# A decoder layer with windowed attention, cross attention and gated experts

A Trainium2 kernel in raw Bass, and a series of changes to it. Each change is traced through the code, then its result is given.

The kernel runs the batches as one unrolled first pass, a hardware loop and an unrolled tail, and each engine follows a list of work sorted by position; window 1 holds the late work of the previous batch. The tensor engine makes the projections (`slot`), the scores, the transposes (`turn`) and the value products. The scalar engine takes exponentials and copies high parts, the vector engine takes row maxima, reciprocals and low parts, and the Pool engine finishes the rotary sums, normalises probabilities and runs the layer norms. From the second batch on, most scores are three products of high and low parts of queries and keys. Semaphore counts order every hand-over, and several semaphores are seeded so that the first waits pass.

## The inputs

The reference program's inputs, by name, type and shape:

~~~text
x: float32 [4, 256, 256]
ctx_1024: float32 [4, 256, 128]
L0_attn_q_kernel: float32 [256, 2048]
L0_attn_k_kernel: float32 [256, 512]
L0_attn_v_kernel: float32 [256, 512]
L0_attn_out_kernel: float32 [2048, 256]
L0_xattn_Wq: float32 [128, 128]
L0_xattn_bq: float32 [128]
L0_xattn_Wk: float32 [128, 128]
L0_xattn_bk: float32 [128]
L0_ffn_shared_w1: float32 [2, 256, 176]
L0_ffn_shared_b1: float32 [2, 176]
L0_ffn_shared_w2: float32 [2, 176, 256]
L0_ffn_shared_b2: float32 [2, 256]
L0_ffn_routed_w1: float32 [16, 256, 176]
L0_ffn_routed_b1: float32 [16, 176]
L0_ffn_routed_w2: float32 [16, 176, 256]
L0_ffn_routed_b2: float32 [16, 256]
L0_ffn_centroids: float32 [16, 256]
L0_ffn_bias: float32 [16]
~~~

## The kernel

This version passes the check below. Parts that the changes do not touch are left out, as marked.

~~~python
from contextlib import ExitStack
import itertools
import numpy as np
import concourse.bass as bass
from concourse import mybir
F32 = mybir.dt.float32
F32R = mybir.dt.float32r
ALU = mybir.AluOpType
ACT = mybir.ActivationFunctionType
AX = mybir.AxisListType
P = 128
B, T, C = 4, 256, 256
KC = C // P
TT = T // P
NT = B * TT
H, HK, D = 16, 4, 128
G = H // HK
W = 128
SCALE = float(1.0 / np.sqrt(D))
MASKED = -1e30
CX = 128
CROSS = 2 * D + 64
NS, NR, KR, FF = 2, 16, 4, 176
NE = NS + NR
F = NE * FF
NC = -(-F // P)
LAST = F - (NC - 1) * P
UNGATED = NS * FF // P
TOP = NC - 1
UP_COLS = LAST + NR
DOWN_ROWS = LAST + NR + NS
NI = 2 * NC
AFTER = 3
EPS = 1e-5
THETA = 10000.0
N = B * T
HALF = 512
NEVER = -3e38
FAR = 3e38
I32 = mybir.dt.int32
RSQRT_BITS = 0x5F3759DF
NEWTON = 3
NEWTON_STEPS = 2 + 3 * NEWTON
SLOT_AT = {"q0": -1.5, "k0": -1.25, "q1": -0.75, "q2": -0.5, "q3": 1.75,
           "k1": 2.75, "q4": 4.75, "v1": 5.5, "v0": 6.5, "q5": 7.25, "q6": 7.75, "q7": 11,
           "n": 25.5, "m0": 26.5, "m1": 26.75, "y": 29.35}
WINDOW = -2.5
def in_window(at):
    w = int((at - WINDOW) // H)
    return w, at - H * w
SLOTS = sorted(SLOT_AT, key=lambda s: in_window(SLOT_AT[s])[1])
NSLOT = len(SLOTS)
LATE = [s for s in SLOTS if in_window(SLOT_AT[s])[0] == 1]
FILLS = [(turn, s) for turn in range(B + 1) for s in SLOTS if (turn if s in LATE else turn < B)]
ROPES = [s for s in SLOTS if s[0] in "kq"]
NROPE = len(ROPES)
HALVED = [s for s in ROPES if s != "q7"]
SPLITS = [s for s in SLOTS if s[0] == "v"]
NSPLIT = len(SPLITS)
LAST_M = [s for s in SLOTS if s[0] == "m"][-1]
LAST_V = [s for s in SLOTS if s[0] == "v"][-1]
RING = 2
AHEAD = RING
WORK_AT = {
    "pe": {"score": 0, "slot": 0, "turn": 3, "values0": 7.25, "values1": 9, "out0": 9.25,
           "out1": 11},
    "act": {"next x": 11.6, "slot": 0, "high": 1.2, "exp": 0.74, "probs_hi": 3, "heads_hi0": 7.25, "heads_hi1": 9.25,
            "normed 1": 25.2, "normed 2": 28.95},
    "dve": {"slot": 0, "top": -0.5, "recip": 0.74, "probs_lo": 3, "heads_lo0": 7.25, "heads_lo1": 9,
            "residual": 22.75, "moments 1": 23, "moments 2": 26.75},
    "pool": {"next x": 11.7, "slot": 0, "low": 0.35, "normalise": 0.5, "norm 1": 22.75, "norm 2": 26.75, "keep": 28.75},
}
LATER = {"act": {"y": -0.05}, "dve": {"n": -0.5, "m0": -0.75, "m1": -0.25, "y": -0.25}}
PIECE_NAMES = ["q0", "k", "q1", "q2", "v", "q3", "o0", "o1", "o2", "o3"]
PIECE_AT = dict(zip(PIECE_NAMES, (-2.1, -2.05, -2.0, 2.2, 2.3, 5.4, 6.6, 8.1, 10.1, 12.1)))
ONCE_AT = {
    "pe": {"cross 0": -2.6, "cross 1": -2.4, "energy 0": -2.3, "energy 1": -2.25,
           "attT 0": 1.1, "energy 2": 2.2, "attT 1": 2.6, "energy 3": 3.3, "attT 2": 6.0, "attT 3": 6.9},
    "act": {"cross 0": -2.6, "x": -2.5, "cross 1": -2.4, "e_exp 0": -0.98, "e_exp 1": -0.4, "attT 0": 1.3,
            "attT 1": 2.75, "e_exp 2": 3.1, "e_exp 3": 4.1, "attT 2": 6.2, "attT 3": 7.1},
    "dve": {"cross 0": -2.6, "cross 1": -2.4, "e_top 0": -1.3, "e_top 1": -0.9, "e_rsum 0": -0.85, "e_rsum 1": 0.55,
            "e_top 2": 2.6, "e_rsum 2": 3.3, "e_top 3": 3.55, "e_rsum 3": 4.3},
    "pool": {"x": -2.45, "e_norm 0": -0.85, "e_norm 1": 0.6, "e_norm 2": 3.3, "e_norm 3": 4.4},
}
def window_order(engine):
    events = []
    for work, lag in WORK_AT[engine].items():
        if work in ("high", "low"):
            events += [(SLOT_AT[s] + lag, work, s) for s in HALVED]
        elif work == "slot":
            events += [(SLOT_AT[s] + lag + LATER.get(engine, {}).get(s, 0), work, s) for s in SLOTS if engine != "pool" or s in ROPES]
        elif work in ("residual", "keep") or " " in work:
            events.append((lag, work, 0))
        elif work[-1] in "01":
            events += [(G * g + lag, work, g) for g in range(HK)]
        else:
            events += [(h + lag, work, h) for h in range(H)]
    turns = [(in_window(at)[1], in_window(at)[0], work, of) for at, work, of in events]
    assert all(window in (0, 1) for _, window, _, _ in turns), engine
    turns += [(at, "once", name, 0) for name, at in ONCE_AT[engine].items()]
    if engine in ("act", "dve"):
        turns += [(PIECE_AT[name], "once", "piece", PIECE_NAMES.index(name)) for name in PIECE_NAMES]
    return [(window, work, of) for _, window, work, of in sorted(turns, key=lambda e: e[0])]
def take_turn(engine, b, windows, doers):
    for window, work, of in window_order(engine):
        if window not in windows:
            continue
        if window == "once":
            doers["once"](work, of)
        else:
            doers[work](b - window, of)
def slot_count(b, s):
    turn = b + (s in LATE)
    if isinstance(turn, int):
        return FILLS.index((turn, s)) + 1
    return NSLOT * turn - len(LATE) + SLOTS.index(s) + 1
def freed_count(b, s):
    turn, n = b + (s in LATE), SLOTS.index(s)
    if isinstance(turn, int):
        before = [i for i, (_, other) in enumerate(FILLS[:slot_count(b, s) - 1]) if (n - SLOTS.index(other)) % 2 == 0]
        return before[-1] + 1 if before else 0
    return NSLOT * turn - len(LATE) + n - 1
def rope_count(b, s):
    return NROPE * b + ROPES.index(s) + 1
def halved_count(b, s):
    return len(HALVED) * b + HALVED.index(s) + 1
def split_count(b, s):
    return NSPLIT * b + SPLITS.index(s) + 1
def head_count(b, h):
    return H * b + h + 1 + AHEAD
def place(engine, name):
    return ORDER[engine].index(name) + 1
def pv_count(b, g, blk):
    return 2 * HK * b + 2 * g + blk + 2
def half_of(i):
    return divmod(i, NC)
def rows_of(i):
    return LAST if i % NC == TOP else P
def up_cols(c):
    return UP_COLS if c == TOP else P
def down_rows(c):
    return DOWN_ROWS if c == TOP else P
def is_top(i):
    return i % NC == TOP
def nth_up(i):
    return i - i // NC
def step_of(u):
    return u + u // (NC - 1)
NU = 2 * (NC - 1)
def split_place(c):
    return 1 if c == TOP else c + 2
def gate_count(i):
    h, c = half_of(i)
    return h * (NC - UNGATED) + c - UNGATED + 1
# ... lines 155 to 163 left out
def down_count(i):
    return i + 1 - (i >= NC)
NORM_TILES = ((0, 4), (4, 6), (6, 7), (7, 8))
NORM_ORDER = [("stats", 0), ("var", 0), ("shift", 0), ("stats", 1), ("var", 1), ("stats", 2), ("shift", 1),
              ("var", 2), ("stats", 3), ("var", 3), ("shift", 2), ("shift", 3)]
STORED_BY_ACT = 6
BY_DVE = (0, 1, 7)
BY_ACT = (2, 3, 4, 5, 6)
def final_count(work, g):
    count = 0
    for w, n in NORM_ORDER:
        a, z = NORM_TILES[n]
        count += {"stats": z - a, "var": z - a, "shift": 2 if n < len(NORM_TILES) - 1 else 1}[w]
        if (w, n) == (work, g):
            return count
def gates_loaded(i):
    return 16 * sum(len(gate_parts(j)) for j in range(i % 3, i + 1, 3) if j % NC >= UNGATED)
# ... lines 181 to 188 left out
def window_mask():
    p, j = np.arange(W)[:, None], np.arange(2 * W)[None, :]
    return np.where((j >= p) & (j <= p + W), np.float32(0), np.float32(MASKED)).astype(np.float32)
def decoder_layer(nc, x, xt, cross_0, cross_1, pieces, w1, w2, small, tables_c, ident_c, out, gates_d):
    es = ExitStack()
    with es:
        def sb(name, shape, dt=F32, where=es):
            return where.enter_context(nc.sbuf_tensor(name, shape, dt))
        def sem(name):
            return es.enter_context(nc.semaphore(name))
        bank = [es.enter_context(nc.psum_tensor(f"bank{i}", [P, HALF], F32)) for i in range(8)]
# ... lines 200 to 225 left out
        HT = NT // 2
        SC = NR + 4
# ... lines 228 to 290 left out
        EARLY = 9
# ... lines 292 to 302 left out
        GATE_ROWS = slice(LAST, LAST + NR + NS)
# ... lines 304 to 337 left out
        def heads4(t, j):
            return t[:, :, j * HALF:(j + 1) * HALF]
# ... lines 340 to 343 left out
        PIECES = [by_name[name] for name in PIECE_NAMES]
        def piece_low(e, name):
            e.wait_ge(w_lo, PIECE_NAMES.index(name) + 1)
        def stage_view(n):
            return stage[:, n % 4, :].rearrange("p (k n) -> p k n", k=PIECES[n][2])
        def place_of(c):
            n = split_place(c) - 1
            return (w_early, n) if n < EARLY else (w_late, n - EARLY)
        def w1_hi(c, k):
            t, at = place_of(c)
            return t[:, at, k * P:k * P + up_cols(c)]
        def w1_hi_both(c):
            t, at = place_of(c)
            return t[:, at, 0:KC * P].rearrange("p (k f) -> p k f", k=KC)[:, :, 0:up_cols(c)]
        def w2_hi(c):
            t, at = place_of(c)
            return t[0:down_rows(c), at, KC * P:KC * P + C]
        def w1_part(w, c, k=None):
            cols = slice(c * P, c * P + up_cols(c))
            return w[:, :, cols] if k is None else w[:, k, cols]
        def w2_part(w, c):
            return w[0:down_rows(c), c, :]
        W_CHUNKS = ((0, UNGATED), (UNGATED, 8), (8, 16), (16, TOP), (TOP, NC))
        def w_group(c):
            return [g for g, (a, z) in enumerate(W_CHUNKS) if a <= c < z][0]
# ... lines 369 to 372 left out
        Y_PLACE = [(6, 0), (6, 1), (7, 0), (7, 1), (0, 0), (0, 1), (1, 0), (5, 0)]
        def y_tile(t):
            b, half = Y_PLACE[t]
            return bank[b][:, half * C:(half + 1) * C]
        def starts_bank(t):
            return Y_PLACE[t][1] == 0
        def second_queries(j):
            return queryT[:, j % 4, :, W:2 * W]
        def hid_of(i):
            h, c = half_of(i)
            return top_hid[h][0:DOWN_ROWS, :] if c == TOP else hid[:, nth_up(i) % 2, :]
        def is_last(b, g, blk):
            return isinstance(b, int) and b == B - 1 and g == HK - 1 and blk == 1
        def pv_of(b, g, blk):
            return prob_bank[1] if is_last(b, g, blk) else pv_bank
        E_BANK = [6, 7, 6, 7]
# ... lines 389 to 391 left out
        def _(sp):
# ... lines 393 to 405 left out
            def load_next_x(b):
                sp.wait_ge(x_done, b + 1)
                sp.dma_start(xraw[:].rearrange("p k t -> p (k t)"),
                             xt[bass.ds(b + 1, 1)].rearrange("a p n -> p (a n)")).then_inc(ld_xt, 16)
# ... lines 410 to 421 left out
            def store_gates(h):
                sp.wait_ge(gatesT_done, h + 1)
                sp.dma_start(gates_d[h], top_hid[h][LAST:LAST + NR, :]).then_inc(gates_out, 16)
                sp.wait_ge(gates_out, 16 * (h + 1))
            def load_gates(i):
                for expert, a, z in gate_parts(i):
                    sp.dma_start(gate_rows[a:z, i % 3, :],
                                 gates_d[i // NC, expert:expert + 1, :].broadcast_to((z - a, HALF))).then_inc(ld_gates[i % 3], 16)
            def store_x(t):
                if t in BY_DVE:
                    sp.wait_ge(x3_by_dve, BY_DVE.index(t) + 1)
                else:
                    sp.wait_ge(x3_by_act, BY_ACT.index(t) + 1)
                sp.dma_start(out_v[:, t, :], res[:, t, :]).then_inc(stored, 16)
            store_gates(0)
# ... lines 437 to 455 left out
        def _(e):
            def keep_busy(n):
                for _ in range(n):
                    nc.tensor.matmul(bank[2][:], idle_rows[:, 0:P], idle_rows[:, 0:HALF], start=True, stop=True)
            def three(o, sh, sl, mh, ml, first, last, **kw):
                nc.tensor.matmul(o, sh, mh, start=first, stop=False, **kw)
                nc.tensor.matmul(o, sh, ml, start=False, stop=False, **kw)
                return nc.tensor.matmul(o, sl, mh, start=False, stop=last, **kw)
# ... lines 464 to 473 left out
            def turn_logits(h):
                e.wait_ge(logits_out, h + 1)
                rows = slice(LAST, LAST + NR)
                for t in range(HT):
                    mm = nc.tensor.transpose(logits[:, t * NR:(t + 1) * NR], top_hid[h][rows, t * P:(t + 1) * P],
                                             ident[rows, rows])
                mm.then_inc(routed, 1)
            def turn_gates(h):
                e.wait_ge(gates_done, h + 1)
                for t in range(HT):
                    own = gates[:, h, t * (NR + NS):t * (NR + NS) + DOWN_ROWS]
                    mm = nc.tensor.transpose(gates_bank[0:DOWN_ROWS, t * P:(t + 1) * P], own, ident[:])
                mm.then_inc(gates_turned, 1)
# ... lines 487 to 522 left out
            def down_pair(i, u):
                return down_tiles(i, (2 * u, 2 * u + 1))
            def down_tiles(i, tiles):
# ... lines 526 to 533 left out
                return mm
            def slot(b, s):
                n, kind, j = SLOTS.index(s), s[0], int(s[1:] or 0)
                o = proj_bank[n % 2]
# ... lines 538 to 557 left out
                else:
                    wh, wl = (wk_hi, wk_lo) if kind == "k" else (wq_hi, wq_lo)
                    piece_low(e, "k" if kind == "k" else f"q{j // 2}")
                    e.wait_ge(x_done, b + 1)
                    for a in range(2):
# ... lines 563 to 566 left out
                mm.then_inc(projected, 1)
            def score(b, h):
                s = h // 2
                needed = max((f"q{s}", f"k{h // 8}"), key=ROPES.index)
                e.wait_ge(rope_add, rope_count(b, needed))
                e.wait_ge(score_read, head_count(b, h - 2))
                q = queryT[:, s % 4, h % 2, :]
                o = score_bank[h % 2]
                nc.tensor.matmul(o[:, 0:W], q[:, 0:W], keyT[:, h // G, 0:W], start=True, stop=True)
                if h >= H - 2 or isinstance(b, int) and b == 0:
                    mm = nc.tensor.matmul(o[:, W:3 * W], q[:, W:2 * W], keyT[:, h // G, :], start=True, stop=True)
                else:
                    e.wait_ge(low_done, halved_count(b, needed))
                    mm = three(o[:, W:3 * W], q_hi[:, s % 4, h % 2, :], q_lo[:, s % 4, h % 2, :],
                               k_hi[h // 8][:, h // G % 2, :], k_lo[h // 8][:, h // G % 2, :], True, True)
                mm.then_inc(scored, 1)
            def turn(b, h):
                if isinstance(b, int) and b == 0 and h == 0:
                    e.wait_ge(ld_ident, 16)
                e.wait_ge(norm_done, head_count(b, h))
                e.wait_ge(pT_done, head_count(b, h - 2))
                for k in range(3):
# ... lines 589 to 591 left out
            def values(b, g, blk):
                e.wait_ge(pT_done, head_count(b, G * g + G - 1))
                e.wait_ge(emptied, slot_count(b, LAST_V))
                if isinstance(b, int) and b == 0 and g == 0 and blk == 0:
                    after("act", "attT 2")
                if not is_last(b, g, blk):
# ... lines 598 to 623 left out
            def step(mm, name):
                assert ORDER["pe"][n[0]] == name, (ORDER["pe"][n[0]], name)
                n[0] += 1
                mm.then_inc(pe, 1)
            def after(engine, name):
                e.wait_ge({'act': act, 'dve': dve}[engine], place(engine, name))
            def once(work, of):
                if work[:-2] == "cross":
                    h = int(work[-1])
# ... lines 633 to 651 left out
                else:
# ... lines 653 to 658 left out
                            mm = nc.tensor.transpose(bank[E_BANK[c]][:, k * T + t * P:k * T + (t + 1) * P],
                                                     e_exp[:, c, t, k * P:(k + 1) * P], ident[:])
                    step(mm, work)
            doers = {"slot": slot, "score": score, "turn": turn, "once": once,
                     "values0": lambda b, g: values(b, g, 0), "values1": lambda b, g: values(b, g, 1),
                     "out0": lambda b, g: project_out(b, g, 0), "out1": lambda b, g: project_out(b, g, 1)}
            e.wait_ge(idle_set, 1)
            keep_busy(1)
            take_turn("pe", 0, (0, "once"), doers)
            piece_low(e, "o3")
            with e.Fori(1, B) as b:
                take_turn("pe", b, (0, 1), doers)
            z = B - 1
            score(z, 14)
            score(z, 15)
            turn(z, 11)
            up_top(0)
            turn(z, 12)
            values(z, 2, 0)
# ... lines 678 to 716 left out
        def _(e):
            def piece(n):
                e.wait_ge(ld_stage[n % 4], 16 * (n // 4 + 1))
                nc.scalar.copy(PIECES[n][0], stage_view(n)).then_inc(w_hi, 1)
            def split(c):
                if c == TOP:
                    e.wait_ge(rope_add, NROPE * B)
                    e.wait_ge(projected, max(slot_count(B - 1, s) for s in SLOTS if s[0] in "kqv"))
                if split_place(c) - 1 == EARLY:
                    e.wait_ge(pv_done, pv_count(B - 1, HK - 1, 1))
                g = w_group(c)
                e.wait_ge(ld_w[g], 32)
                nc.scalar.copy(w1_hi_both(c), w1_part(w1_raw, c)).then_inc(w1_hi_done, 1)
                nc.scalar.copy(w2_hi(c), w2_part(w2_raw, c)).then_inc(w2_hi_done, 1)
            def relu(i):
                u = nth_up(i)
# ... lines 733 to 737 left out
            def top_out(h):
                e.wait_ge(top_up_done, h + 1)
                nc.scalar.copy(top_hid[h][LAST:UP_COLS, :], top_bank[h][LAST:UP_COLS, :]).then_inc(logits_out, 1)
                nc.scalar.activation(top_hid[h][0:LAST, :], top_bank[h][0:LAST, :], ACT.Relu,
                                     bias=b1_cols[0:LAST, TOP:NC]).then_inc(top_relu_done, 1)
            def hid_high(i):
# ... lines 744 to 751 left out
                if i >= 3:
                    e.wait_ge(y_done, down_count(i - 3))
                nc.scalar.copy(hid_hi[0:down_rows(c), i % 3, :], hid_of(i)).then_inc(hid_hi_done, 1)
            def score_exp(h):
                e.wait_ge(routed, h + 1)
                nc.scalar.activation(sig[:].rearrange("p t r -> p (t r)"), logits, ACT.Exp, scale=-1.0).then_inc(score_exp_done, 1)
            def final_std(g):
                a, o = NORM_TILES[g]
                e.wait_ge(eps_set, 1)
                e.wait_ge(final, final_count("var", g))
                nc.scalar.activation(ln_std[:, a:o], ln_mv[:, a:o, 1:2].rearrange("p t a -> p (t a)"), ACT.Sqrt,
                                     bias=ln_eps[:, 0:1]).then_inc(std_done, 1)
            def final_scale(g, tiles):
                e.wait_ge(final, final_count("shift", g))
                for t in tiles:
                    if t in BY_ACT:
                        nc.scalar.activation(res[:, t, :], y_tile(t), ACT.Identity, bias=ln_shift[:, t:t + 1],
                                             scale=ln_rstd[:, t:t + 1]).then_inc(x3_by_act, 1)
            def split_x(b):
                e.wait_ge(ld_xt, 16 * (b + 1))
                nc.scalar.copy(xT_hi[:], xraw[:]).then_inc(x_hi_done, 1)
            def slot(b, s):
                n, kind, j = SLOTS.index(s), s[0], int(s[1:] or 0)
                if kind in "nm":
# ... lines 776 to 778 left out
                if kind == "y":
                    e.wait_ge(w_lo, len(PIECES))
                    e.sem_inc(act_passed, 1)
                    nc.scalar.copy(x2T_hi[:, :, bass.ds(b * T, T)],
                                   o[:].rearrange("p (k t) -> p k t", k=KC)).then_inc(x2_hi_done, 1)
                elif kind == "v":
                    nc.scalar.copy(v_hi[:, j, :], o[:]).then_inc(split_hi, 1)
                else:
                    r = ROPES.index(s)
                    if not (isinstance(b, int) and b == 0 and r < 2):
                        e.wait_ge(rope_add, rope_count(b, s) - 2)
                    half = D // 2
                    nc.scalar.copy(swapped[0:half, r % 2, :], o[half:D, :])
                    nc.scalar.copy(swapped[half:D, r % 2, :], o[0:half, :]).then_inc(swap_done, 1)
            def high(b, s):
                if isinstance(b, int) and b == 0:
                    return
                j = int(s[1])
                e.wait_ge(rope_add, rope_count(b, s))
                if s[0] == "k":
                    e.wait_ge(w_lo, len(PIECES))
                    ins = nc.scalar.copy(k_hi[j], keyT[:, 2 * j:2 * j + 2, :])
                else:
                    ins = nc.scalar.copy(q_hi[:, j % 4, :, :], second_queries(j))
                ins.then_inc(high_done, 1)
            def softmax_exp(b, h):
                u, w = h % 2, h % RING
                e.wait_ge(score_read, head_count(b, h))
                e.wait_ge(norm_done, head_count(b, h - RING))
                nc.scalar.activation(probs[:, w, 0:W], scores[:, u, 0:W], ACT.Exp, bias=ntop[:, u, 0:1],
                                     scale=-1.0, accum_out=psums[:, w, 0:1])
                nc.scalar.activation(probs[:, w, W:3 * W], scores[:, u, W:3 * W], ACT.Exp, bias=ntop[:, u, 1:2],
                                     scale=-1.0, accum_out=psums[:, w, 1:2]).then_inc(exp_done, 1)
            def normed(b, which):
                m = 2 * b + which
                e.wait_ge(newton_done, NEWTON_STEPS * (m + 1))
                e.sem_inc(act_passed, 1)
                for t in range(TT):
                    ins = nc.scalar.activation(xln[:, t, :], xln[:, t, :], ACT.Identity, bias=newton[:, 2, t:t + 1],
                                               scale=newton[:, 0, t:t + 1])
                ins.then_inc(ln_done, 1)
            def probs_hi(b, h):
                e.wait_ge(turned, head_count(b, h))
                nc.scalar.copy(pT_hi[:, (h // G) % 2, :, h % G, :],
                               prob_bank[h % 2][:, 0:3 * W].rearrange("p (k q) -> p k q", k=3)).then_inc(pT_hi_done, 1)
            def heads_hi(b, g, blk):
                e.wait_ge(pv_done, pv_count(b, g, blk))
                nc.scalar.copy(oT_hi[:, blk, :], pv_of(b, g, blk)[:]).then_inc(oT_hi_done, 1)
            n = [0]
            def step(ins, name):
                assert ORDER["act"][n[0]] == name, (ORDER["act"][n[0]], name)
                n[0] += 1
                ins.then_inc(act, 1)
            def after(name):
                e.wait_ge(pe, place("pe", name))
            def after_dve(name):
                e.wait_ge(dve, place("dve", name))
            def once(work, of):
                if work == "x":
                    split_x(0)
# ... lines 839 to 851 left out
                    step(ins, work)
                else:
                    c = int(work[-1])
                    after(work)
                    step(nc.scalar.copy(attT[:, c, :, :].rearrange("p k r -> p (k r)"), bank[E_BANK[c]][:]), work)
            for s in (exp_done, pT_hi_done):
                e.sem_inc(s, AHEAD)
            for s in (oT_hi_done, pv_done):
                e.sem_inc(s, 1)
            e.sem_inc(high_done, len(HALVED))
            doers = {"next x": lambda b, _: split_x(b + 1), "slot": slot, "high": high, "exp": softmax_exp, "probs_hi": probs_hi, "once": once,
                     "heads_hi0": lambda b, g: heads_hi(b, g, 0), "heads_hi1": lambda b, g: heads_hi(b, g, 1),
                     "normed 1": lambda b, _: normed(b, 0), "normed 2": lambda b, _: normed(b, 1)}
            take_turn("act", 0, (0, "once"), doers)
            with e.Fori(1, B - 1) as b:
                take_turn("act", b, (0, 1), doers)
            take_turn("act", B - 1, (0, 1), dict(doers, **{"next x": lambda b, _: None}))
            z = B - 1
            split(TOP)
            softmax_exp(z, 13)
            softmax_exp(z, 14)
            probs_hi(z, 11)
            e.wait_ge(ld_small, 16)
            top_out(0)
            probs_hi(z, 12)
            softmax_exp(z, 15)
            heads_hi(z, 2, 0)
# ... lines 879 to 926 left out
            final_scale(2, [6])
            e.wait_ge(x3_by_act, len(BY_ACT))
            e.dma_start(out_v[:, STORED_BY_ACT, :], res[:, STORED_BY_ACT, :]).then_inc(stored, 16)
        @block.vector
        def _(e):
            low = lambda o, full, hi: nc.vector.tensor_tensor(o, full, hi.bitcast(F32), ALU.subtract)
            def piece(n):
                e.wait_ge(w_hi, n + 1)
                low(PIECES[n][1], stage_view(n), PIECES[n][0]).then_inc(w_lo, 1)
            def gate(i):
                if i % NC < UNGATED:
# ... lines 938 to 946 left out
            def hid_low(i):
                n = down_rows(i % NC)
                e.wait_ge(hid_hi_done, i + 1)
                low(hid_lo[0:n, i % 3, :], hid_of(i), hid_hi[0:n, i % 3, :]).then_inc(hid_done, 1)
            def twice(h, u):
                e.wait_ge(y_done, down_count(NC * h + u))
# ... lines 953 to 963 left out
            def gating_step(ins):
                g[0] += 1
                ins.then_inc(gating, 1)
            def gating_settled():
                e.wait_ge(gating, g[0])
# ... lines 969 to 1002 left out
            def copy_gates(h):
                e.wait_ge(gates_turned, h + 1)
                if h == 0:
                    e.wait_ge(rope_add, NROPE * B)
                nc.vector.tensor_copy(top_hid[h][GATE_ROWS, :], gates_bank[GATE_ROWS, :]).then_inc(gatesT_done, 1)
            def slot(b, s):
                n, kind, j = SLOTS.index(s), s[0], int(s[1:] or 0)
                o = proj_bank[n % 2]
                if kind == "y":
                    e.wait_ge(x2_hi_done, b + 1)
                    tokens = bass.ds(b * T, T)
                    low(x2T_lo[:, :, tokens], o[:].rearrange("p (k t) -> p k t", k=KC), x2T_hi[:, :, tokens]).then_inc(emptied, 1)
                    return
                if kind == "n":
# ... lines 1017 to 1023 left out
                if kind == "v":
                    e.wait_ge(split_hi, split_count(b, s))
                    low(v_lo[:, j, :], o[:], v_hi[:, j, :]).then_inc(emptied, 1)
                    return
                r = ROPES.index(s)
                if isinstance(b, int) and b == 0 and r == 0:
                    e.wait_ge(ld_tables, 16)
                e.wait_ge(swap_done, rope_count(b, s))
                if not (isinstance(b, int) and b == 0 and r < 2):
                    e.wait_ge(rope_add, rope_count(b, s) - 2)
                two = lambda a: a.rearrange("p (a t) -> p a t", a=2)
                both = lambda a: a.rearrange("p (a t) -> p a t", a=1).broadcast_to((P, 2, T))
                nc.vector.tensor_tensor(two(by_cos[:, r % 2, :]), two(o[:]), both(cos_t), ALU.mult).then_inc(emptied, 1)
                nc.vector.tensor_tensor(two(by_sin[:, r % 2, :]), two(swapped[:, r % 2, :]), both(sin_t),
                                        ALU.mult).then_inc(rope_mul, 1)
            def mask_and_top(b, h):
                u = h % 2
                e.wait_ge(scored, H * b + h + 1)
                e.wait_ge(exp_done, head_count(b, h - 2))
                e.sem_inc(dve_passed, 1)
                o = score_bank[u]
                nc.vector.tensor_tensor_reduce(scores[:, u, 0:W], o[:, 0:W], mask[:, W:2 * W], -SCALE, FAR,
                                               ALU.add, ALU.min, ntop[:, u, 0:1])
                nc.vector.tensor_tensor_reduce(scores[:, u, W:3 * W], o[:, W:3 * W], mask, -SCALE, FAR,
                                               ALU.add, ALU.min, ntop[:, u, 1:2]).then_inc(score_read, 1)
            def recip(b, h):
                e.wait_ge(exp_done, head_count(b, h))
                nc.vector.reciprocal(rsums[:, h % RING, :], psums[:, h % RING, :]).then_inc(rsum_done, 1)
            def probs_lo(b, h):
                e.wait_ge(pT_hi_done, head_count(b, h))
                g = (h // G) % 2
                low(pT_lo[:, g, :, h % G, :], prob_bank[h % 2][:, 0:3 * W].rearrange("p (k q) -> p k q", k=3),
                    pT_hi[:, g, :, h % G, :]).then_inc(pT_done, 1)
            def heads_lo(b, g, blk):
                e.wait_ge(oT_hi_done, pv_count(b, g, blk))
                low(oT_lo[:, blk, :], pv_of(b, g, blk)[:], oT_hi[:, blk, :]).then_inc(oT_done, 1)
            def residual(b, _):
                e.wait_ge(attn_done, b + 1)
                if not (isinstance(b, int) and b == 0):
                    e.wait_ge(projected, slot_count(b - 1, "y"))
                    e.wait_ge(kept, b)
                nc.vector.tensor_tensor(xln[:], attn_bank[:].rearrange("p (t c) -> p t c", t=TT),
                                        res[:, bass.ds(b * TT, TT), :], ALU.add).then_inc(res_done, 1)
            def moments_of(b, which):
                m = 2 * b + which
                if which == 0:
                    e.wait_ge(res_done, b + 2)
                else:
                    e.wait_ge(emptied, slot_count(b, LAST_M))
                e.sem_inc(dve_passed, 1)
                for t in range(TT):
                    ins = nc.vector.bn_stats(bn[:, t, :], xln[:, t, :])
                ins.then_inc(stats_done, 1)
                e.wait_ge(stats_done, m + 1)
                if which or not (isinstance(b, int) and b == 0):
                    e.wait_ge(ln_done, m)
                e.sem_inc(dve_passed, 1)
                for t in range(TT):
                    ins = nc.vector.bn_aggr(moments[:, t, :], bn[:, t, :])
                ins.then_inc(aggr_done, 1)
                e.wait_ge(aggr_done, m + 1)
                var = moments[:, :, 1:2].rearrange("p t a -> p (t a)")
                nc.vector.tensor_scalar(var_eps[:], var, EPS, 1.0, ALU.add, ALU.mult)
                nc.vector.tensor_scalar(negated[:, 1, :], moments[:, :, 0:1].rearrange("p t a -> p (t a)"), -1.0, None, ALU.mult)
                nc.vector.tensor_scalar(negated[:, 0, :], var, EPS, -0.5, ALU.add, ALU.mult).then_inc(moments_done, 1)
            n = [0]
            def step(ins, name):
                assert ORDER["dve"][n[0]] == name, (ORDER["dve"][n[0]], name)
                n[0] += 1
                ins.then_inc(dve, 1)
            def after(name):
                e.wait_ge(pe, place("pe", name))
            def after_act(name):
                e.wait_ge(act, place("act", name))
            def once(work, of):
                if work == "piece":
                    piece(of)
# ... lines 1101 to 1105 left out
                elif work[:-2] == "e_top":
                    c = int(work[-1])
                    after(f"energy {c}")
                    step(nc.vector.tensor_reduce(e_ntop[:, c, :], bank[E_BANK[c]][:].rearrange("p (t s) -> p t s", t=TT),
                                                 AX.X, ALU.max, negate=True), work)
                else:
                    c = int(work[-1])
                    after_act(f"e_exp {c}")
                    step(nc.vector.reciprocal(e_rsum[:, c, :], e_sum[:, c, :]), work)
            for s in (score_read, rsum_done, pT_done):
                e.sem_inc(s, AHEAD)
            for s in (oT_done, res_done):
                e.sem_inc(s, 1)
            doers = {"slot": slot, "top": mask_and_top, "recip": recip, "probs_lo": probs_lo, "once": once,
                     "heads_lo0": lambda b, g: heads_lo(b, g, 0), "heads_lo1": lambda b, g: heads_lo(b, g, 1),
                     "residual": residual, "moments 1": lambda b, _: moments_of(b, 0),
                     "moments 2": lambda b, _: moments_of(b, 1)}
            nc.vector.memset(idle_rows[:, 0:HALF], 1.0).then_inc(idle_set, 1)
            nc.vector.memset(choice[:, :, NR:SC], NEVER)
            nc.vector.memset(ln_eps[:], EPS).then_inc(eps_set, 1)
            nc.vector.memset(gates[:], 1.0)
            take_turn("dve", 0, (0, "once"), doers)
            e.wait_ge(ld_res, 16)
            with e.Fori(1, B) as b:
                take_turn("dve", b, (0, 1), doers)
            f = [0]
            def final_step(ins):
                f[0] += 1
                ins.then_inc(final, 1)
# ... lines 1135 to 1143 left out
            def final_var(g):
                a, o = NORM_TILES[g]
                e.wait_ge(final, final_count("stats", g))
                for t in range(a, o):
                    final_step(nc.vector.bn_aggr(ln_mv[:, t, :], ln_stats[:, t, :]))
                assert f[0] == final_count("var", g)
# ... lines 1150 to 1158 left out
            def final_norm(g):
                a, o = NORM_TILES[g]
                for t in range(a, o):
                    if t in BY_DVE:
                        nc.vector.tensor_scalar(res[:, t, :], y_tile(t), ln_mv[:, t, 0:1], ln_rstd[:, t:t + 1],
                                                ALU.subtract, ALU.mult).then_inc(x3_by_dve, 1)
            z = B - 1
            e.wait_ge(projected, max(slot_count(z, s) for s in SLOTS if s[0] in "kqv"))
# ... lines 1167 to 1235 left out
            final_norm(3)
        @block.gpsimd
        def _(e):
            def slot(b, s):
                if s[0] not in "kq":
                    return
                r, j = ROPES.index(s), int(s[1])
                o = keyT[:, 2 * j:2 * j + 2, :] if s[0] == "k" else queryT[:, j % 4, :, :]
                e.wait_ge(rope_mul, rope_count(b, s))
                nc.gpsimd.tensor_tensor(o.rearrange("p a t -> p (a t)"), by_cos[:, r % 2, :], by_sin[:, r % 2, :],
                                        ALU.add).then_inc(rope_add, 1)
            def low_parts(b, s):
                if isinstance(b, int) and b == 0:
                    return
                j = int(s[1])
                e.wait_ge(high_done, halved_count(b, s))
                if s[0] == "k":
                    ins = nc.gpsimd.tensor_tensor(k_lo[j], keyT[:, 2 * j:2 * j + 2, :], k_hi[j].bitcast(F32), ALU.subtract)
                else:
                    ins = nc.gpsimd.tensor_tensor(q_lo[:, j % 4, :, :], second_queries(j), q_hi[:, j % 4, :, :].bitcast(F32), ALU.subtract)
                ins.then_inc(low_done, 1)
            def normalise(b, h):
                u = h % RING
                e.wait_ge(rsum_done, head_count(b, h))
                e.wait_ge(turned, head_count(b, h - RING))
                e.sem_inc(pool_passed, 1)
                nc.gpsimd.tensor_scalar(nprobs[:, u, 0:W], probs[:, u, 0:W], rsums[:, u, 0:1], 1.0, ALU.mult, ALU.mult)
                nc.gpsimd.tensor_scalar(nprobs[:, u, W:3 * W], probs[:, u, W:3 * W], rsums[:, u, 1:2], 1.0,
                                        ALU.mult, ALU.mult).then_inc(norm_done, 1)
            def up_low(c):
                e.wait_ge(w1_hi_done, split_place(c))
                nc.gpsimd.tensor_tensor(w1_part(w1_lo, c), w1_part(w1_raw, c), w1_hi_both(c).bitcast(F32),
                                        ALU.subtract).then_inc(w1_done, 1)
            def down_low(c):
                e.wait_ge(w2_hi_done, split_place(c))
                nc.gpsimd.tensor_tensor(w2_part(w2_lo, c), w2_part(w2_raw, c), w2_hi(c).bitcast(F32),
                                        ALU.subtract).then_inc(w2_done, 1)
            def split_low(c):
                up_low(c)
                down_low(c)
            def keep(b, _):
                e.wait_ge(ln_done, 2 * b + 2)
                e.sem_inc(pool_passed, 1)
                nc.gpsimd.tensor_copy(res[:, bass.ds(b * TT, TT), :], xln[:]).then_inc(kept, 1)
            def layer_norm(b, which):
                m = 2 * b + which
                done = [0]
                def settled(ins):
                    done[0] += 1
                    ins.then_inc(newton_done, 1)
                    e.wait_ge(newton_done, NEWTON_STEPS * m + done[0])
                e.wait_ge(moments_done, m + 1)
                e.sem_inc(pool_passed, 1)
                y = newton[:, 0, :]
                by_root = lambda a, n: a.rearrange("p (a t) -> p a t", a=1).broadcast_to((P, n, TT))
                settled(nc.gpsimd.tensor_scalar(y.bitcast(I32), var_eps[:].bitcast(I32), -0.5, float(RSQRT_BITS),
                                                ALU.mult, ALU.add))
                settled(nc.gpsimd.tensor_tensor(newton[:, 1:3, :], negated[:], by_root(y, 2), ALU.mult))
                for _ in range(NEWTON):
                    settled(nc.gpsimd.tensor_tensor(factor[:], y, newton[:, 1, :], ALU.mult))
                    e.sem_inc(pool_passed, 1)
                    settled(nc.gpsimd.tensor_scalar(factor[:], factor[:], 1.5, 1.0, ALU.add, ALU.mult))
                    settled(nc.gpsimd.tensor_tensor(newton[:], newton[:], by_root(factor[:], 3), ALU.mult))
                assert done[0] == NEWTON_STEPS
            def x_low(b):
                e.wait_ge(x_hi_done, b + 1)
                nc.gpsimd.tensor_tensor(xT_lo[:], xraw[:], xT_hi[:].bitcast(F32), ALU.subtract).then_inc(x_done, 1)
            def once(work, of):
                if work == "x":
                    x_low(0)
                    return
                c = int(work[-1])
                e.wait_ge(dve, place("dve", f"e_rsum {c}"))
                for t in range(TT):
                    ins = nc.gpsimd.tensor_scalar(e_exp[:, c, t, :], e_exp[:, c, t, :], e_rsum[:, c, t:t + 1], 1.0,
                                                  ALU.mult, ALU.mult)
                ins.then_inc(e_normed, 1)
            for s in (norm_done, turned):
                e.sem_inc(s, AHEAD)
            e.sem_inc(low_done, len(HALVED))
            doers = {"next x": lambda b, _: x_low(b + 1), "once": once, "slot": slot, "low": low_parts, "normalise": normalise, "keep": keep, "norm 1": lambda b, _: layer_norm(b, 0),
                     "norm 2": lambda b, _: layer_norm(b, 1)}
            take_turn("pool", 0, (0, "once"), doers)
            with e.Fori(1, B - 1) as b:
                take_turn("pool", b, (0, 1), doers)
            take_turn("pool", B - 1, (0, 1), dict(doers, **{"next x": lambda b, _: None}))
            z = B - 1
            up_low(TOP)
            normalise(z, 13)
            normalise(z, 14)
            normalise(z, 15)
            down_low(TOP)
            for c in range(6):
                split_low(c)
            layer_norm(z, 0)
            for c in range(6, 11):
                split_low(c)
# ... lines 1333 to 1338 left out
def once_order(engine, steps):
    return [n for w in sorted(ONCE_AT[engine], key=ONCE_AT[engine].get) for n in steps.get(w, [w])]
ORDER = {
# ... lines 1342 to 1368 left out
def kernel(**inputs):
# ... lines 1370 to 1373 left out
    for name, a in laid_out(inputs).items():
        a = np.ascontiguousarray(a)
        arrays[f"in_{name}"] = a
        args.append(nc.dram_tensor(f"in_{name}", a.shape, mybir.dt.from_np(a.dtype), kind="ExternalInput").ap())
    out = nc.dram_tensor("out", (B, T, C), F32, kind="ExternalOutput").ap()
    gates_d = nc.dram_tensor("gates_d", (2, NR, HALF), F32, kind="Internal").ap()
# ... lines 1380 to 1383 left out
~~~

## The check

Each version is built for the chip and then run in the instruction-level simulator with its race detector on. The run must end, and the outputs must be finite and agree with the reference within bounds. A version can fail by a data race (a PSUM bank conflict among them), a semaphore race, a deadlock, NaN or inf, wrong values, a read of memory that it has not written, or a refusal by the build. The simulator fills memory that was never written with NaN and refuses most reads of bytes that still belong to an earlier tile.

## Change 1, to the kernel above

~~~diff
--- before.py
+++ after.py
@@ -665,7 +665,6 @@
             e.wait_ge(idle_set, 1)
             keep_busy(1)
             take_turn("pe", 0, (0, "once"), doers)
-            piece_low(e, "o3")
             with e.Fori(1, B) as b:
                 take_turn("pe", b, (0, 1), doers)
             z = B - 1
~~~

The change removes the tensor engine's wait for the `o3` piece, `piece_low(e, "o3")`, between the first batch and the `Fori` loop. Two things are to be checked: whether every `project_out` in the loop reads the `o2` and `o3` pieces only after their `w_lo` increments, and whether the reads of `k_hi` and `k_lo` in `score` stay ordered after `w_lo` reaches `len(PIECES)`.

`piece_low(e, "o3")` waits for `w_lo` to reach 10, and vector `piece(9)`, at 12.1 in the first pass, gives the tenth increment. In the loop the first `project_out` is `out1` of group 1 at position -1, and `score(b - 1, 15)` stands before it there. That score waits for `score_read` to reach `head_count(b - 1, 13)`, which is 16 when `b` is 1: the seed of 2 and heads 0 to 13. `mask_and_top` for head 13 is at 12.5 in the first pass, behind `piece(9)`. The Trainium skill's PSUM page calls the vector queue a strict FIFO, so all ten pieces are split before any `project_out` of the loop.

`score` reads `k_hi` and `k_lo` after `low_done` reaches `halved_count(b, needed)`, and `needed` is the later of the query and key slots. With a seed of 9, `k0` of batch 1 needs 11, so two real splits. Pool adds them after `high_done`, and scalar `high` writes `k_hi[j]` after `e.wait_ge(w_lo, len(PIECES))`. This chain does not pass through the removed line, so both places hold.

Verdict: it passes the check.

Result: the version passed the check.

## Change 2, to the kernel above

~~~diff
--- before.py
+++ after.py
@@ -797,7 +797,8 @@
                 e.wait_ge(rope_add, rope_count(b, s))
                 if s[0] == "k":
                     e.wait_ge(w_lo, len(PIECES))
-                    ins = nc.scalar.copy(k_hi[j], keyT[:, 2 * j:2 * j + 2, :])
+                    g = 1 - j
+                    ins = nc.scalar.copy(k_hi[j][:, g:, :], keyT[:, 2 * j + g:2 * j + 2, :])
                 else:
                     ins = nc.scalar.copy(q_hi[:, j % 4, :, :], second_queries(j))
                 ins.then_inc(high_done, 1)
~~~

The change makes the scalar engine's `high` copy only the second half of the `k0` keys into `k_hi[0]`, while `k1` is still copied whole. Two things are to be checked: whether every element of `k_hi[0]` that `low_parts` reads has been written, and whether `score` for heads 0 to 7 finds the current batch's keys in `k_hi[0]`.

For `k0`, `j` is 0 and `g` is 1, so `high` writes `k_hi[0][:, 1:, :]` from `keyT[:, 1:2, :]`, one of two key heads. Pool's `low_parts` still subtracts all of `k_hi[0]`, index 0 included, once `high_done` reaches 11 in the first loop pass: the seed of 9, `q0` and `k0`. In the batch before, `high` returned at once because `b` was the integer 0. Both `high` for a key and the `y` slot, which writes `x2T_hi`, wait for `w_lo` to reach `len(PIECES)`, which points to the key parts lying in the space of `x2T_hi`, over `stage`. The first `y` copy stands at 13.3 of this pass; Pool's subtraction stands at -0.9. Index 0 therefore has no writer before it, and the subtraction reads bytes that still belong to `stage`.

In `score`, heads 4 to 7 use index 1, which holds the batch's keys, while heads 0 to 3 use index 0. That is a second fault, met later: `score(b, 0)` waits for `low_done` to reach 11, which the Pool subtraction itself must add. On a chip, heads 0 to 3 would multiply leftover staged weights.

Verdict: it reads memory that it has not written, or goes out of bounds.

Result: the version read memory that it had not written, or went out of bounds.

~~~text
RuntimeError: Attempt to read data for sbuf tensor x2T_hi (id: 72) accessed memory that's potentially conflicting with
  - stage (line 196, 
~~~

## Change 3, to the kernel above

~~~diff
--- before.py
+++ after.py
@@ -41,10 +41,12 @@
 RSQRT_BITS = 0x5F3759DF
 NEWTON = 3
 NEWTON_STEPS = 2 + 3 * NEWTON
-SLOT_AT = {"q0": -1.5, "k0": -1.25, "q1": -0.75, "q2": -0.5, "q3": 1.75,
-           "k1": 2.75, "q4": 4.75, "v1": 5.5, "v0": 6.5, "q5": 7.25, "q6": 7.75, "q7": 11,
+SLOT_AT = {"q0": -1.25, "k0": -1, "q1": -0.75, "q2": -0.5, "q3": 1.75,
+           "k1": 2.75, "q4": 4, "v1": 5.5, "v0": 6.5, "q5": 5.25, "q6": 7.75, "q7": 11,
            "n": 25.5, "m0": 26.5, "m1": 26.75, "y": 29.35}
 WINDOW = -2.5
+FROM = 4
+HALVED_AT = {"k0": 1.6, "q2": 1.9, "q3": 3.9, "k1": 4.9, "q4": 5.85, "q5": 6.9, "q6": 9.6}
 def in_window(at):
     w = int((at - WINDOW) // H)
     return w, at - H * w
~~~

The change moves the `q0`, `k0`, `q4` and `q5` entries of `SLOT_AT` and defines `FROM` and `HALVED_AT`, which nothing else here reads. Two things are to be checked: whether each `low_done` count awaited in `score` can be reached given where `high`, `probs_hi` and `turn` now fall, and whether the reordered slots overwrite `queryT` only after its last readers.

`HALVED` still leaves out only `q7`, and the `high` lag is still 1.2, so the `high` copies of `q0` and `k0` fall at -0.05 and 0.2 on the scalar queue. Between them, at 0, stands `probs_hi` for head 13 of the previous batch (13 + 3 - 16).

In the first loop pass, `score(b, 0)` has `needed` equal to `k0` and waits for `low_done` to reach 9 + 2 = 11. The seed of 9 and `q0` give 10. The eleventh is Pool's `low_parts` for `k0`, which waits for `high_done` to reach 11; that too is 9 + 1 = 10. The scalar engine is held at `probs_hi` for head 13, which needs `turned` at 16; the seed of 2 and turns 0 to 12 give 15. Turn 13 is at position 0 on the tensor queue, behind `score(b, 0)`. The circle is closed.

As for `queryT`, Pool writes `q4` at 4 and `q5` at 5.25. Before them `normalise(b, 3)` and `normalise(b, 4)` wait for turns 1 and 2, which follow scores 0 to 3. That place is ordered, but the loop stops at `score(b, 0)`.

Verdict: it deadlocks.

Result: the version deadlocked.

~~~text
DeadlockException: Deadlock detected!
simulate(): machine quiescent with 13 timeline(s) still parked — deadlock:
  Core 0: PE waits for PL, PL waits for ACT, ACT waits for PE.
  The program has branches, so an instruction said to be still to come may never run.
  Core 0: PE is stuck at I-797 (Matmult, kernel.py:463): low_done (Sem115) is 10 and must be >= 11. PL I-4871 (TensorTensor, kernel.py:1257) adds 1 on each pass of its loop, and PL is stuck in that loop at I-4879; 17 more instructions would add to it.
  Core 0: PL is stuck at I-4879 (TensorTensor, kernel.py:1255): high_done (Sem114) is 10 and must be >= 11. ACT I-2826 (TensorCopy, kernel.py:804) adds 1 on each pass of its loop, and ACT is stuck in that loop at I-2828; 17 more instructions would add to it.
[cut]
~~~

## Change 4, to the kernel above

~~~diff
--- before.py
+++ after.py
@@ -41,7 +41,7 @@
 RSQRT_BITS = 0x5F3759DF
 NEWTON = 3
 NEWTON_STEPS = 2 + 3 * NEWTON
-SLOT_AT = {"q0": -1.5, "k0": -1.25, "q1": -0.75, "q2": -0.5, "q3": 1.75,
+SLOT_AT = {"q0": -1.7, "k0": -2.2, "q1": -0.75, "q2": -0.5, "q3": 1.75,
            "k1": 2.75, "q4": 4.75, "v1": 5.5, "v0": 6.5, "q5": 7.25, "q6": 7.75, "q7": 11,
            "n": 25.5, "m0": 26.5, "m1": 26.75, "y": 29.35}
 WINDOW = -2.5
@@ -64,15 +64,15 @@
 WORK_AT = {
     "pe": {"score": 0, "slot": 0, "turn": 3, "values0": 7.25, "values1": 9, "out0": 9.25,
            "out1": 11},
-    "act": {"next x": 11.6, "slot": 0, "high": 1.2, "exp": 0.74, "probs_hi": 3, "heads_hi0": 7.25, "heads_hi1": 9.25,
+    "act": {"next x": 11.6, "slot": 0, "high": 1.1, "exp": 0.74, "probs_hi": 3, "heads_hi0": 7.25, "heads_hi1": 9.25,
             "normed 1": 25.2, "normed 2": 28.95},
     "dve": {"slot": 0, "top": -0.5, "recip": 0.74, "probs_lo": 3, "heads_lo0": 7.25, "heads_lo1": 9,
             "residual": 22.75, "moments 1": 23, "moments 2": 26.75},
-    "pool": {"next x": 11.7, "slot": 0, "low": 0.35, "normalise": 0.5, "norm 1": 22.75, "norm 2": 26.75, "keep": 28.75},
+    "pool": {"next x": 11.7, "slot": 0, "low": 1.2, "normalise": 0.5, "norm 1": 22.75, "norm 2": 26.75, "keep": 28.75},
 }
 LATER = {"act": {"y": -0.05}, "dve": {"n": -0.5, "m0": -0.75, "m1": -0.25, "y": -0.25}}
-PIECE_NAMES = ["q0", "k", "q1", "q2", "v", "q3", "o0", "o1", "o2", "o3"]
-PIECE_AT = dict(zip(PIECE_NAMES, (-2.1, -2.05, -2.0, 2.2, 2.3, 5.4, 6.6, 8.1, 10.1, 12.1)))
+PIECE_NAMES = ["k", "q0", "q1", "q2", "v", "q3", "o0", "o1", "o2", "o3"]
+PIECE_AT = dict(zip(PIECE_NAMES, (-2.38, -2.36, -2.34, 2.2, 2.3, 5.4, 6.6, 8.1, 10.1, 12.1)))
 ONCE_AT = {
     "pe": {"cross 0": -2.6, "cross 1": -2.4, "energy 0": -2.3, "energy 1": -2.25,
            "attT 0": 1.1, "energy 2": 2.2, "attT 1": 2.6, "energy 3": 3.3, "attT 2": 6.0, "attT 3": 6.9},
~~~

The change places the `k0` slot ahead of `q0`, both earlier, loads piece `k` first, and shifts the lags of `high` and `low`. Two things are to be checked: whether the `stage` loads, `w_hi` and `w_lo` follow the new `PIECE_NAMES` order, and whether the earlier slots leave no cycle of waits through `scored`, `rope_add`, `high_done` and `low_done`.

`window_order` numbers pieces by `PIECE_NAMES.index(name)`, `PIECES` is built from the same list, and `piece_low` waits for that index plus one. `k` is thus piece 0 and `q0` piece 1 on all three engines. `piece(n)` waits for `ld_stage[n % 4]` to reach `16 * (n // 4 + 1)`: staging slots 0 and 1, count 16 each. Positions -2.38 and -2.36 give `w_hi` and `w_lo` in index order, ahead of the slots at -2.2 and -1.7, which need `w_lo` at 1 and 2.

`score(b, 0)` now needs `q0`, `low_done` at 9b + 2. The Pool slots of `k0` and `q0`, at -2.2 and -1.7, precede the `high` copies at -1.1 and -0.6, and those precede `probs_hi` of head 13 at 0, which waits behind this score. The low of `q0` ties at -0.5 with `normalise` of head 15, but `low` comes first in `WORK_AT`. Heads 2, 4, 6, 8, 10 and 12 have lows at 0.45, 0.7, 2.95, 5.95, 8.45 and 8.95, before `normalise(b, h - 1)` at `h - 0.5`. No score waits for work behind itself.

Verdict: it passes the check.

Result: the version passed the check.

## Change 5, to the kernel above

~~~diff
--- before.py
+++ after.py
@@ -1250,7 +1250,9 @@
                 j = int(s[1])
                 e.wait_ge(high_done, halved_count(b, s))
                 if s[0] == "k":
-                    ins = nc.gpsimd.tensor_tensor(k_lo[j], keyT[:, 2 * j:2 * j + 2, :], k_hi[j].bitcast(F32), ALU.subtract)
+                    g = 1 - j
+                    ins = nc.gpsimd.tensor_tensor(k_lo[j][:, g:, :], keyT[:, 2 * j + g:2 * j + 2, :],
+                                                  k_hi[j][:, g:, :].bitcast(F32), ALU.subtract)
                 else:
                     ins = nc.gpsimd.tensor_tensor(q_lo[:, j % 4, :, :], second_queries(j), q_hi[:, j % 4, :, :].bitcast(F32), ALU.subtract)
                 ins.then_inc(low_done, 1)
~~~

The change makes the Pool engine's `low_parts` compute only the second half of `k_lo[0]` for `k0`, while `k1` is still computed whole. Two things are to be checked: whether every part of `k_lo[0]` that `score` reads for heads 0 to 7 is written for that batch, and whether the sliced `k_lo`, `keyT` and `k_hi` operands cover the same keys.

For `k0`, `g` is 1, so Pool writes `k_lo[0][:, 1:, :]` only, while `score` picks `k_lo[h // 8][:, h // G % 2, :]`: index 0 for heads 0 to 3, index 1 for heads 4 to 7. In the first loop pass `score(b, 0)` waits for `low_done` to reach 11. The seed of 9 and the increments of `q0` and `k0` give it, since the shorter subtraction still increments. Its first product uses `q_hi` and `k_hi[0]`, which `high` wrote whole. The second passes `ml`, `k_lo[0][:, 0, :]`, as the moving operand.

`low_parts` returned at once for batch 0, so that half has no earlier writer. Since `high` for a key and the `y` slot both wait for the last piece, it appears to lie in the space of `x2T_lo`, over `stage`, and the first vector `y` write of `x2T_lo` stands at 13.1 of this pass, against position 0 for the score. The second product reads bytes that still belong to `stage`.

The sliced operands do agree: `k_lo[0]`, `keyT` and `k_hi[0]` all start at key head 1, and for `k1`, `g` is 0 and all cover key heads 2 and 3. The agreement does not supply index 0; on a chip heads 0 to 3 would add products with leftover weights.

Verdict: it reads memory that it has not written, or goes out of bounds.

Result: the version read memory that it had not written, or went out of bounds.

~~~text
RuntimeError: Attempt to read data for sbuf tensor x2T_lo (id: 73) accessed memory that's potentially conflicting with
  - stage (line 196, 
~~~
